# A change to a kernel

A Trainium2 kernel in Tile for eight cores. Each change is traced through the code before it is run; then its result is given, and at the end why.

## The inputs

From the reference program:

~~~python
kernel_name = 'mk_prb_d1_jaxref_r8_148c53'
~~~

The reference program's inputs, by name, type and shape, before any split over the cores:

~~~text
L0_attn_x: bfloat16 [8, 256, 256]
L0_attn_w_qkv: bfloat16 [768, 256]
L0_attn_b_qkv: bfloat16 [768]
L0_attn_w_o: bfloat16 [256, 256]
L0_attn_b_o: bfloat16 [256]
L0_ffn_gate_w: bfloat16 [64, 256]
L0_ffn_w_gate_up: bfloat16 [64, 352, 256]
L0_ffn_w_down: bfloat16 [64, 256, 176]
L0_ffn_ws_gate_up: bfloat16 [704, 256]
L0_ffn_ws_down: bfloat16 [256, 352]
~~~

## The kernel

This version passes the check below.

~~~python
import concourse.bass as bass
from concourse import mybir
BF = mybir.dt.bfloat16
F32 = mybir.dt.float32
ALU = mybir.AluOpType
AF = mybir.ActivationFunctionType
ET = mybir.EngineType
GROUPS = [list(range(8))]
C = 48
NSL = 8 * C
BIG = 3.0e38
def input_shard_spec():
    ax = ("core_a", "core_b", "hbm")
    return {
        "L0_attn_x": (ax, None, None),
        "L0_ffn_w_gate_up": (ax, None, None),
        "L0_ffn_w_down": (ax, None, None),
    }
def kernel(tc, ins, outs):
    from contextlib import ExitStack
    with ExitStack() as st:
        sb = st.enter_context(tc.tile_pool(name="sb", bufs=1))
        wk = st.enter_context(tc.tile_pool(name="wk", bufs=3))
        pt = st.enter_context(tc.tile_pool(name="pt", bufs=2, space=bass.MemoryType.PSUM))
        ps = st.enter_context(tc.tile_pool(name="ps", bufs=5, space=bass.MemoryType.PSUM))
        pa = st.enter_context(tc.tile_pool(name="pa", bufs=1, space=bass.MemoryType.PSUM))
        Kern(tc, ins, outs[0], sb, wk, pt, ps, pa).run()
class Kern:
    def __init__(self, tc, ins, out, sb, wk, pt, ps, pa):
        self.tc, self.nc, self.ins, self.out = tc, tc.nc, ins, out
        self.sb, self.wk, self.pt, self.ps, self.pa = sb, wk, pt, ps, pa
    def f(self):
        return self.ps.tile([128, 512], F32, name="psb", tag="b")
    def b(self):
        return self.pt.tile([128, 1024], BF, name="ptb", tag="t")
    def cp(self, eng, o, i):
        if eng is self.nc.scalar:
            eng.copy(o, i)
        else:
            eng.tensor_copy(o, i)
    def tile(self, shape, dt, name):
        return self.sb.tile(shape, dt, name=name)
    def loads(self):
        nc, ins, tile = self.nc, self.ins, self.tile
        S, A = nc.sync, nc.scalar
        self.x = tile([128, 2, 256], BF, "x")
        S.dma_start(out=self.x[:], in_=ins["L0_attn_x"].rearrange("o (t p) f -> p (o t) f", p=128))
        self.gw = tile([64, 256], BF, "gw")
        A.dma_start(out=self.gw[:], in_=ins["L0_ffn_gate_w"][:, :])
        self.wqkv = tile([128, 6, 256], BF, "wqkv")
        wq = ins["L0_attn_w_qkv"].rearrange("(t p) f -> p t f", p=128)
        S.dma_start(out=self.wqkv[:, 0:4], in_=wq[:, 0:4])
        wgu, wd = ins["L0_ffn_w_gate_up"], ins["L0_ffn_w_down"]
        self.wguA = tile([128, 8, 2, 256], BF, "wguA")
        self.wguB = tile([112, 8, 256], BF, "wguB")
        nc.gpsimd.memset(self.wguB[32:64], 0.0)
        self.wdn = tile([128, 8, 2, 176], BF, "wdn")
        bq = ins["L0_attn_b_qkv"]
        self.bqk16 = tile([128, 4], BF, "bqk16")
        def wpair(ep):
            e2 = slice(2 * ep, 2 * ep + 2)
            for u in range(2):
                S.dma_start(out=self.wguA[:, e2, u], in_=wgu[e2, 176 * u:176 * u + 128, :].rearrange("e p f -> p e f"))
            for u in range(2):
                S.dma_start(out=self.wguB[64 * u:64 * u + 48, e2],
                            in_=wgu[e2, 176 * u + 128:176 * u + 176, :].rearrange("e p f -> p e f"))
            S.dma_start(out=self.wdn[:, e2], in_=wd[e2].rearrange("e (p i) f -> p e i f", i=2))
        S.dma_start(out=self.bqk16[:], in_=bq[0:512].rearrange("(t p) -> p t", p=128))
        S.dma_start(out=self.wqkv[:, 4:6], in_=wq[:, 4:6])
        self.bv = tile([128, 256], BF, "bv")
        S.dma_start(out=self.bv[:], in_=bq[512:768].rearrange("(o f) -> o f", o=1).broadcast_to([128, 256]))
        wpair(0)
        self.wo = tile([128, 2, 256], BF, "wo")
        wpair(1)
        S.dma_start(out=self.wo[:], in_=ins["L0_attn_w_o"].rearrange("(p i) f -> p i f", i=2))
        wpair(2)
        wpair(3)
        self.wsg = tile([128, 6, 256], BF, "wsg")
        wsg = ins["L0_ffn_ws_gate_up"]
        S.dma_start(out=self.wsg[:, 0:5], in_=wsg[0:640].rearrange("(t p) f -> p t f", p=128))
        S.dma_start(out=self.wsg[0:64, 5], in_=wsg[640:704])
        self.wsd = tile([128, 2, 352], BF, "wsd")
        S.dma_start(out=self.wsd[:], in_=ins["L0_ffn_ws_down"].rearrange("(p i) f -> p i f", i=2))
        self.bo = tile([128, 256], BF, "bo")
        S.dma_start(out=self.bo[:], in_=ins["L0_attn_b_o"].rearrange("(o f) -> o f", o=1).broadcast_to([128, 256]))
    def consts(self):
        nc, tile = self.nc, self.tile
        P, V = nc.gpsimd, nc.vector
        self.ones = tile([128, 128], BF, "ones")
        V.memset(self.ones[:], 1.0)
        self.wz = tile([128, 512], BF, "wz")
        V.memset(self.wz[:], 0.0)
        self.ident = tile([128, 128], BF, "ident")
        P.affine_select(out=self.ident[:], in_=self.ones[:], compare_op=ALU.is_equal, fill=0.0, base=0,
                        pattern=[[-1, 128]], channel_multiplier=1)
        self.mhalf = tile([128, 2], F32, "mhalf")
        V.memset(self.mhalf[:], -0.5)
        self.Lx = tile([128, 2, 66], F32, "Lx")
        V.memset(self.Lx[:, :, 64:66], BIG)
        self.tri = tile([128, 128], BF, "tri")
        P.affine_select(out=self.tri[:], in_=self.ones[:], compare_op=ALU.is_gt, fill=0.0, base=0,
                        pattern=[[1, 128]], channel_multiplier=-1)
        self.vaug = tile([128, 2, 16, 17], BF, "vaug")
        V.memset(self.vaug[:, :, :, 16:17], 1.0)
    def consts2(self):
        nc, tile = self.nc, self.tile
        P = nc.gpsimd
        self.iota = tile([128, 2, 32, 8], BF, "iota")
        P.iota(self.iota[:, 0], pattern=[[1, 32], [0, 8]], base=-64, channel_multiplier=0,
               allow_small_or_imprecise_dtypes=True)
        P.iota(self.iota[:, 1], pattern=[[-1, 32], [0, 8]], base=-33, channel_multiplier=0,
               allow_small_or_imprecise_dtypes=True)
        pid = tile([128, 2], mybir.dt.int32, "pid")
        P.iota(pid[:], pattern=[[16, 2]], base=0, channel_multiplier=1)
        pm = tile([128, 2], mybir.dt.int32, "pmi")
        self.nc.vector.tensor_scalar(pm[:], pid[:], 16, None, ALU.bitwise_and)
        self.par = tile([128, 2], F32, "par")
        self.nc.vector.tensor_scalar(self.par[:], pm[:], 1.0 / 16.0, None, ALU.mult)
        self.thr = tile([128, 3, 64], F32, "thr")
        P.memset(self.thr[:, 0:2], 32.0)
        P.memset(self.thr[:, 2], float(C))
    def route_a(self):
        nc, tile = self.nc, self.tile
        V, A, P, T = nc.vector, nc.scalar, nc.gpsimd, nc.tensor
        warm = self.f()
        for _ in range(4):
            T.matmul(warm[:], self.ones[:], self.wz[:], start=True, stop=True)
        p1 = self.b()
        for h in range(2):
            for t in range(2):
                T.transpose(p1[:, h * 256 + t * 128:h * 256 + t * 128 + 128], self.x[:, t, h * 128:h * 128 + 128],
                            self.ident[:])
        xT = tile([128, 2, 256], BF, "xT")
        A.copy(xT[:], p1[:, 0:512].rearrange("p (a b) -> p a b", a=2))
        for h in range(2):
            T.transpose(p1[:, 512 + h * 64:512 + h * 64 + 64], self.gw[:, h * 128:h * 128 + 128], self.ident[0:64, 0:64])
        gwT = tile([128, 2, 64], BF, "gwT")
        V.tensor_copy(gwT[:], p1[:, 512:640].rearrange("p (a b) -> p a b", a=2))
        self.pl = pl = self.f()
        for h in range(2):
            T.matmul(pl[:, 128:192], self.ones[:], gwT[:, h], start=(h == 0), stop=(h == 1))
        for t in range(2):
            for h in range(2):
                T.matmul(pl[:, t * 64:t * 64 + 64], xT[:, h, t * 128:t * 128 + 128], gwT[:, h],
                         start=(h == 0), stop=(h == 1))
        st6 = tile([128, 2, 6], F32, "st6")
        mv = tile([128, 2, 2], F32, "mv")
        for t in range(2):
            V.bn_stats(st6[:, t], self.x[:, t])
        for t in range(2):
            V.bn_aggr(mv[:, t], st6[:, t])
        var2 = tile([128, 2], F32, "var2")
        V.tensor_scalar(var2[:], mv[:, :, 1], 1e-5, None, ALU.add)
        self.rstd = rstd = tile([128, 2], F32, "rstd")
        P.tensor_tensor(rstd[:], var2[:], self.mhalf[:], ALU.pow)
        self.nm = nm = tile([128, 2], F32, "nm")
        V.tensor_scalar(nm[:], mv[:, :, 0], -1.0, None, ALU.mult)
        self.sg = sg = tile([128, 64], F32, "sgs")
        V.tensor_copy(sg[:], pl[:, 128:192])
        self.v8 = v8 = tile([128, 2, 8], F32, "v8")
        for t in range(2):
            V.scalar_tensor_tensor(self.Lx[:, t, 0:64], sg[:], nm[:, t:t + 1], pl[:, t * 64:t * 64 + 64], ALU.mult, ALU.add)
            V.max(v8[:, t], self.Lx[:, t, 0:64])
        self.vm = vm = tile([128, 2], F32, "vm")
        V.tensor_copy(vm[:], v8[:, :, 0])
        V.memset(v8[:, :, 6:8], BIG)
        rep = tile([128, 2, 66], F32, "rep")
        for t in range(2):
            V.match_replace(rep[:, t], v8[:, t], self.Lx[:, t], -BIG)
        self.M = M = tile([128, 2, 64], BF, "M")
        V.tensor_tensor(M[:], rep[:, :, 0:64], self.Lx[:, :, 0:64], ALU.not_equal)
        nmr = tile([128, 2], F32, "nmr")
        V.tensor_tensor(nmr[:], nm[:], rstd[:], ALU.mult)
        self.xn = xn = tile([128, 2, 256], BF, "xn")
        for t in range(2):
            A.activation(xn[:, t], self.x[:, t], AF.Identity, bias=nmr[:, t:t + 1], scale=rstd[:, t:t + 1])
    def route_b(self):
        nc, tile = self.nc, self.tile
        V, A, P, T = nc.vector, nc.scalar, nc.gpsimd, nc.tensor
        M = self.M
        self.pp = pp = self.f()
        T.matmul(pp[:, 0:128], self.tri[:], M[:].rearrange("p t e -> p (t e)"), start=True, stop=True)
        T.matmul(pp[:, 128:256], self.ones[:], M[:].rearrange("p t e -> p (t e)"), start=True, stop=True)
        for t in range(2):
            T.matmul(pp[:, 256:320], self.ones[:], M[:, t], start=(t == 0), stop=(t == 1))
        self.posm = posm = tile([128, 2, 8, 8], BF, "posm")
        for t in range(2):
            V.scalar_tensor_tensor(posm[:, t].rearrange("p j d -> p d j"),
                                   pp[:, t * 64:t * 64 + 64].rearrange("p (d j) -> p d j", d=8),
                                   -64.0, M[:, t].rearrange("p (d j) -> p d j", d=8), ALU.add, ALU.mult)
        self.S = tile([128, 2, 8, 32, 8], BF, "S")
        self.Sw = tile([128, 2, 8, 32, 8], BF, "Sw")
    def onehot(self, jp, eng):
        js = slice(2 * jp, 2 * jp + 2)
        for t in range(2):
            eng.tensor_tensor(self.S[:, t, js], self.posm[:, t, js].unsqueeze(2).broadcast_to([128, 2, 32, 8]),
                              self.iota[:, t].unsqueeze(1).broadcast_to([128, 2, 32, 8]), ALU.is_equal)
    def onehot_w(self, jp, eng):
        js = slice(2 * jp, 2 * jp + 2)
        for t in range(2):
            eng.tensor_tensor(self.Sw[:, t, js], self.S[:, t, js],
                              self.W[:, t, js].unsqueeze(2).broadcast_to([128, 2, 32, 8]), ALU.mult)
    def weights(self):
        nc, tile = self.nc, self.tile
        V, A = nc.vector, nc.scalar
        E = tile([128, 2, 64], F32, "E")
        Z = tile([128, 2], F32, "Z")
        sm = tile([128, 2], F32, "sm")
        nb = tile([128, 2], F32, "nb")
        EM = tile([128, 2, 64], F32, "EM")
        V.scalar_tensor_tensor(nb[:], self.vm[:], -1.0, self.rstd[:], ALU.mult, ALU.mult)
        for t in range(2):
            A.activation(E[:, t], self.Lx[:, t, 0:64], AF.Exp, bias=nb[:, t:t + 1], scale=self.rstd[:, t:t + 1],
                         accum_out=Z[:, t:t + 1])
        over = tile([128, 3, 64], F32, "over")
        V.tensor_tensor(over[:], self.pp[:, 128:320].rearrange("p (a b) -> p a b", a=3), self.thr[:], ALU.is_gt)
        self.ovf = tile([128, 1], F32, "ovf")
        V.reduce_max(self.ovf[:], over[:].rearrange("p a b -> p (a b)"), axis=mybir.AxisListType.X)
        for t in range(2):
            V.scalar_tensor_tensor(EM[:, t], E[:, t], 0.0, self.M[:, t], ALU.add, ALU.mult, accum_out=sm[:, t:t + 1])
        den = tile([128, 2], F32, "den")
        V.scalar_tensor_tensor(den[:], Z[:], 1e-20, sm[:], ALU.mult, ALU.add)
        self.rden = tile([128, 2], F32, "rden")
        V.reciprocal(self.rden[:], den[:])
        self.W = tile([128, 2, 8, 8], BF, "W")
        for t in range(2):
            V.tensor_scalar(self.W[:, t].rearrange("p j d -> p d j"), EM[:, t].rearrange("p (d j) -> p d j", d=8),
                            self.rden[:, t:t + 1], None, ALU.mult)
    def gather(self, jp, cc, engs):
        T = self.nc.tensor
        for jj in range(2):
            j = 2 * jp + jj
            for h in range(2):
                pg = self.f()
                for t in range(2):
                    T.matmul(pg[:, t * 128:t * 128 + 256], self.xn[:, t, h * 128:h * 128 + 128],
                             self.S[:, t, j].rearrange("p c d -> p (c d)"), start=(t == 0), stop=(t == 1),
                             skip_group_check=True)
                self.cp(engs[2 * jj + h], self.xs[:, jp, :, h, jj, :].rearrange("p d c -> p c d"),
                        pg[:, 0:NSL].rearrange("p (c d) -> p c d", c=C))
        inc = cc.remote_dma_broadcast_einops(
            self.xr[:, jp].rearrange("p r h j c -> p r (h j c)"), self.xs[:, jp].rearrange("p d h j c -> p d (h j c)"),
            remote_sem=cc.sems[jp], rearrange="R p S f -> S p R f")
        cc.wait_inc(cc.sems[jp], inc, acquire=[self.xr[:, jp]])
    def qkv_w(self, part):
        T, V = self.nc.tensor, self.nc.vector
        if part == 0:
            self.wqkT = self.tile([128, 2, 512], BF, "wqkT")
            self.wvT = self.tile([128, 2, 256], BF, "wvT")
            p1 = self.b()
            for h in range(2):
                for e in range(4):
                    T.transpose(p1[:, h * 512 + e * 128:h * 512 + e * 128 + 128], self.wqkv[:, e, h * 128:h * 128 + 128],
                                self.ident[:])
            V.tensor_copy(self.wqkT[:].rearrange("p a b -> p (a b)"), p1[:])
        else:
            p1 = self.b()
            for h in range(2):
                for e in range(2):
                    T.transpose(p1[:, h * 256 + e * 128:h * 256 + e * 128 + 128],
                                self.wqkv[:, 4 + e, h * 128:h * 128 + 128], self.ident[:])
            V.tensor_copy(self.wvT[:].rearrange("p a b -> p (a b)"), p1[:, 0:512])
    def xn_t(self):
        T, V = self.nc.tensor, self.nc.vector
        p1 = self.b()
        for h in range(2):
            for t in range(2):
                T.transpose(p1[:, h * 256 + t * 128:h * 256 + t * 128 + 128], self.xn[:, t, h * 128:h * 128 + 128],
                            self.ident[:])
        self.xnT = self.tile([128, 2, 256], BF, "xnT")
        V.tensor_copy(self.xnT[:], p1[:, 0:512].rearrange("p (a b) -> p a b", a=2))
    def qk_prep(self):
        V = self.nc.vector
        self.bqk = self.tile([128, 4], F32, "bqk")
        V.tensor_copy(self.bqk[:], self.bqk16[:])
        self.qT = self.tile([128, 2, 2, 256], BF, "qT")
        self.kT = self.tile([128, 2, 256], BF, "kT")
    def qk(self, g):
        T, V = self.nc.tensor, self.nc.vector
        pq = self.f()
        for w in range(2):
            c0 = w * 256 + g * 128
            for h in range(2):
                T.matmul(pq[:, w * 256:w * 256 + 256], self.wqkT[:, h, c0:c0 + 128], self.xnT[:, h],
                         start=(h == 0), stop=(h == 1))
        V.tensor_scalar(self.kT[:, g], pq[:, 256:512], self.bqk[:, 2 + g:3 + g], None, ALU.add)
        for par in range(2):
            V.tensor_scalar(self.qT[:, par, g], pq[:, 0:256], self.bqk[:, g:g + 1], self.par[:, 1 - par:2 - par],
                            ALU.add, ALU.mult)
    def vproj(self):
        T, V = self.nc.tensor, self.nc.vector
        for t in range(2):
            pv = self.f()
            for h in range(2):
                T.matmul(pv[:, 0:256], self.xnT[:, h, t * 128:t * 128 + 128], self.wvT[:, h], start=(h == 0), stop=(h == 1))
            V.tensor_tensor(self.vaug[:, t, :, 0:16], pv[:, 0:256].rearrange("p (g d) -> p g d", d=16),
                            self.bv[:].rearrange("p (g d) -> p g d", d=16), ALU.add)
    def scores(self, g, par):
        T, A = self.nc.tensor, self.nc.scalar
        if g == 0 and par == 0:
            self.probs = self.tile([128, 16, 2, 256], BF, "probs")
        sps = [self.f() for _ in range(4)]
        for k in range(2):
            for i in range(4):
                r = slice(32 * i, 32 * i + 32)
                T.matmul(sps[i][:, k * 256:k * 256 + 256], self.kT[r, g, k * 128:k * 128 + 128], self.qT[r, par, g, :],
                         start=True, stop=True)
        for i in range(4):
            A.activation(self.probs[:, 8 * g + 2 * i + par].rearrange("p k q -> p (k q)"), sps[i][:], AF.Exp, scale=0.25)
    def pv(self):
        T, V = self.nc.tensor, self.nc.vector
        self.at = at = self.tile([128, 2, 16, 16], BF, "at")
        for q in range(2):
            po = self.f()
            for g in range(16):
                for k in range(2):
                    T.matmul(po[:, g * 17:g * 17 + 17], self.probs[:, g, k, q * 128:q * 128 + 128], self.vaug[:, k, g],
                             start=(k == 0), stop=(k == 1))
            rec = self.wk.tile([128, 16], F32, name="rec")
            pov = po[:, 0:272].rearrange("p (g d) -> p g d", d=17)
            V.reciprocal(rec[:], pov[:, :, 16])
            V.tensor_tensor(at[:, q], pov[:, :, 0:16], rec[:].unsqueeze(2).broadcast_to([128, 16, 16]), ALU.mult)
    def attn_out(self):
        T, V = self.nc.tensor, self.nc.vector
        woT = self.tile([128, 2, 256], BF, "woT")
        p1 = self.b()
        for k in range(2):
            for o in range(2):
                T.transpose(p1[:, k * 256 + o * 128:k * 256 + o * 128 + 128], self.wo[:, o, k * 128:k * 128 + 128], self.ident[:])
        V.tensor_copy(woT[:], p1[:, 0:512].rearrange("p (a b) -> p a b", a=2))
        atT = self.tile([128, 2, 256], BF, "atT")
        p1 = self.b()
        for k in range(2):
            for q in range(2):
                T.transpose(p1[:, k * 256 + q * 128:k * 256 + q * 128 + 128],
                            self.at[:, q].rearrange("p g d -> p (g d)")[:, k * 128:k * 128 + 128], self.ident[:])
        V.tensor_copy(atT[:], p1[:, 0:512].rearrange("p (a b) -> p a b", a=2))
        self.acc = acc = self.pa.tile([128, 2, 2, 128], F32, name="acc")
        for t in range(2):
            T.matmul(acc[:, t], self.ident[:], self.x[:, t].rearrange("p (q i) -> p i q", i=2),
                     start=(t == 0), stop=False, skip_group_check=True)
        for t in range(2):
            for k in range(2):
                T.matmul(acc[:, t].rearrange("p a b -> p (a b)"), atT[:, k, t * 128:t * 128 + 128], woT[:, k],
                         start=False, stop=False, skip_group_check=True)
    def exp_w(self, e, ea, eb):
        T = self.nc.tensor
        p1 = self.b()
        for h in range(2):
            for u in range(2):
                T.transpose(p1[:, h * 384 + u * 128:h * 384 + u * 128 + 128], self.wguA[:, e, u, h * 128:h * 128 + 128],
                            self.ident[:])
            T.transpose(p1[:, h * 384 + 256:h * 384 + 368], self.wguB[:, e, h * 128:h * 128 + 128], self.ident[0:112, 0:112])
        self.cp(ea, self.wguT[:, e, :, 0:368], p1[:, 0:768].rearrange("p (a b) -> p a b", a=2)[:, :, 0:368])
        p1 = self.b()
        for i in range(2):
            T.transpose(p1[:, i * 128:i * 128 + 128], self.wdn[:, e, i, 0:128], self.ident[:])
            T.transpose(p1[0:48, 256 + i * 128:256 + i * 128 + 128], self.wdn[:, e, i, 128:176], self.ident[:])
        self.cp(eb, self.wdT[:, e, 0], p1[:, 0:256])
        self.cp(eb, self.wdT[0:48, e, 1], p1[0:48, 256:512])
    def shared_w(self):
        T, V = self.nc.tensor, self.nc.vector
        self.wsgT = self.tile([128, 2, 704], BF, "wsgT")
        for h in range(2):
            p1 = self.b()
            for e in range(6):
                n = 128 if e < 5 else 64
                T.transpose(p1[:, e * 128:e * 128 + n], self.wsg[0:n, e, h * 128:h * 128 + 128], self.ident[0:n, 0:n])
            V.tensor_copy(self.wsgT[:, h], p1[:, 0:704])
        self.wsdT = self.tile([128, 3, 256], BF, "wsdT")
        p1 = self.b()
        for m in range(3):
            n = 128 if m < 2 else 96
            for i in range(2):
                T.transpose(p1[0:n, m * 256 + i * 128:m * 256 + i * 128 + 128], self.wsd[:, i, m * 128:m * 128 + n], self.ident[:])
        V.tensor_copy(self.wsdT[:, 0:2], p1[:, 0:512].rearrange("p (a b) -> p a b", a=2))
        V.tensor_copy(self.wsdT[0:96, 2], p1[0:96, 512:768])
    def shared(self):
        T, V, A = self.nc.tensor, self.nc.vector, self.nc.scalar
        acts = self.tile([128, 3, 256], BF, "acts")
        for m in range(3):
            n = 128 if m < 2 else 96
            pm = self.f()
            for u in range(2):
                for h in range(2):
                    c0 = u * 352 + m * 128
                    T.matmul(pm[0:n, u * 256:u * 256 + 256], self.wsgT[:, h, c0:c0 + n], self.xnT[:, h],
                             start=(h == 0), stop=(h == 1))
            sil = self.wk.tile([128, NSL], BF, name="sil")
            A.activation(sil[0:n, 0:256], pm[0:n, 0:256], AF.Silu)
            V.tensor_tensor(acts[0:n, m], sil[0:n, 0:256], pm[0:n, 256:512], ALU.mult)
        for t in range(2):
            for m in range(3):
                n = 128 if m < 2 else 96
                T.matmul(self.acc[:, t].rearrange("p a b -> p (a b)"), acts[0:n, m, t * 128:t * 128 + 128], self.wsdT[0:n, m],
                         start=False, stop=False, skip_group_check=True)
    def comb_t(self, j):
        T, V = self.nc.tensor, self.nc.vector
        p1 = self.b()
        for t in range(2):
            for k in range(2):
                T.transpose(p1[:, (t * 2 + k) * 128:(t * 2 + k) * 128 + 128],
                            self.Sw[:, t, j].rearrange("p c d -> p (c d)")[:, k * 128:k * 128 + 128], self.ident[:])
        V.tensor_copy(self.G[:, j].rearrange("p t k m -> p (t k m)"), p1[:, 0:512])
    def scatter(self, j):
        T = self.nc.tensor
        for t in range(2):
            for k in range(2):
                T.matmul(self.acc[:, t].rearrange("p a b -> p (a b)"), self.G[:, j, t, k], self.yr[:, j, t + k],
                         start=False, stop=(j == 7 and k == 1), skip_group_check=True)
    def expert(self, j, cc):
        T, V, A = self.nc.tensor, self.nc.vector, self.nc.scalar
        jp, jj = j // 2, j % 2
        pgs = [self.f() for _ in range(3)]
        for m in (0, 2, 1):
            n = 128 if m < 2 else 112
            for h in range(2):
                T.matmul(pgs[m][0:n, 0:NSL], self.wguT[:, j, h, m * 128:m * 128 + n], self.xr[:, jp, :, h, jj, :],
                         start=(h == 0), stop=(h == 1))
        wk = self.wk
        s0 = wk.tile([128, NSL], BF, name="sil")
        s1 = wk.tile([128, NSL], BF, name="sil1")
        a0 = wk.tile([128, C, 8], BF, name="a0")
        a1 = wk.tile([128, C, 8], BF, name="a1")
        A.activation(s0[:], pgs[0][:, 0:NSL], AF.Silu)
        A.activation(s1[0:48], pgs[2][0:48, 0:NSL], AF.Silu)
        V.tensor_tensor(a1[0:48], s1[0:48].rearrange("p (r c) -> p c r", r=8),
                        pgs[2][64:112, 0:NSL].rearrange("p (r c) -> p c r", r=8), ALU.mult)
        V.tensor_tensor(a0[:], s0[:].rearrange("p (r c) -> p c r", r=8),
                        pgs[1][:, 0:NSL].rearrange("p (r c) -> p c r", r=8), ALU.mult)
        return a0, a1
    def down(self, j, a, cc):
        T, V, A = self.nc.tensor, self.nc.vector, self.nc.scalar
        a0f = a[0][:].rearrange("p c r -> p (c r)")
        a1f = a[1][:].rearrange("p c r -> p (c r)")
        for k0, n, eng in ((0, 2, A), (2, 1, V)):
            py = self.f()
            for k in range(k0, k0 + n):
                o = py[:, (k - k0) * 256:(k - k0) * 256 + 256]
                T.matmul(o, a0f[:, k * 128:k * 128 + 128], self.wdT[:, j, 0], start=True, stop=False)
                T.matmul(o, a1f[0:48, k * 128:k * 128 + 128], self.wdT[0:48, j, 1], start=False, stop=True)
            self.cp(eng, self.ys[:, j, k0:k0 + n].rearrange("p a b -> p (a b)"), py[:, 0:n * 256])
        inc = cc.remote_dma_broadcast_einops(
            self.yr[:, j].rearrange("p k h -> p (k h)"), self.ys[:, j].rearrange("p k h -> p (k h)"),
            remote_sem=cc.sems[4 + j], rearrange="R (c S) f -> S (c R) f", sizes={"c": 16})
        cc.wait_inc(cc.sems[4 + j], inc, acquire=[self.yr[:, j]])
    def run(self):
        tc, nc, tile = self.tc, self.nc, self.tile
        V, A, P = nc.vector, nc.scalar, nc.gpsimd
        self.loads()
        self.consts()
        self.xs = tile([128, 4, 8, 2, 2, C], BF, "xs")
        self.xr = tile([128, 4, 8, 2, 2, C], BF, "xr")
        self.ys = tile([128, 8, 3, 256], BF, "ys")
        self.yr = tile([128, 8, 3, 256], BF, "yr")
        fin = [tile([128, 256], BF, "fin%d" % t) for t in range(2)]
        every = [tile([128, 8, 256], BF, "every%d" % t) for t in range(2)]
        self.wguT = tile([128, 8, 2, 384], BF, "wguT")
        self.wdT = tile([128, 8, 2, 256], BF, "wdT")
        self.G = tile([128, 8, 2, 2, 128], BF, "G")
        with tc.collective(replica_groups=GROUPS, sems=14,
                           shared_outs=[self.xr[:], self.yr[:], every[0][:], every[1][:]]) as cc:
            with tc.manual_schedule(engines={ET.PE}):
                self.consts2()
                self.route_a()
                self.qkv_w(0)
                self.xn_t()
                self.qk_prep()
                self.qk(0)
                self.qk(1)
                self.route_b()
                self.onehot(0, V)
                self.scores(0, 0)
                self.exp_w(0, V, V)
                self.gather(0, cc, (V, V, V, V))
                self.onehot(1, V)
                self.scores(0, 1)
                self.qkv_w(1)
                self.vproj()
                self.weights()
                self.gather(1, cc, (V, V, V, V))
                self.exp_w(1, V, V)
                self.onehot(2, V)
                self.scores(1, 0)
                self.exp_w(2, V, V)
                self.onehot(3, V)
                self.scores(1, 1)
                self.gather(2, cc, (V, A, V, A))
                self.exp_w(3, V, V)
                self.gather(3, cc, (V, A, V, A))
                self.pv()
                self.shared_w()
                self.attn_out()
                self.shared()
                for jp in range(4):
                    self.onehot_w(jp, P)
                pend = None
                for j in range(8):
                    if j + 4 < 8:
                        self.exp_w(j + 4, V, A)
                    a = self.expert(j, cc)
                    if pend is not None:
                        self.down(pend[0], pend[1], cc)
                    pend = (j, a)
                    self.comb_t(j)
                    if j >= 3:
                        self.scatter(j - 3)
                self.down(7, pend[1], cc)
                for j in (5, 6, 7):
                    self.scatter(j)
            o = self.out.rearrange("b (t p) f -> t p b f", p=128)
            for t in range(2):
                V.tensor_tensor(fin[t][:].rearrange("p (q i) -> p i q", i=2), self.acc[:, t],
                                self.bo[:].rearrange("p (q i) -> p i q", i=2), ALU.add)
                inc = cc.remote_dma_broadcast_einops(every[t][:], fin[t][:], remote_sem=cc.sems[12 + t],
                                                     repeat="R p f -> S p R f")
                cc.wait_inc(cc.sems[12 + t], inc, acquire=[every[t][:]])
                nc.sync.dma_start(out=o[t], in_=every[t][:])
~~~

## The check

Each version is built for the chip and then run in the instruction-level simulator with its race detector on. The run must end, and the outputs must be finite and agree with the reference within bounds. A version can fail by a data race, a semaphore race, a deadlock, NaN or inf, wrong values, a read of memory that it has not written, or a refusal by the build. The simulator fills memory that was never written with NaN and refuses most reads of bytes that still belong to an earlier tile. Tile gives a tile its slot at its first write; tiles of one tag take their slots in the order in which the code first writes them, while other ready work may be reordered; a deadlock over slots is found when the kernel is built.

## Change 1, to the kernel above

~~~diff
--- before.py
+++ after.py
@@ -13,8 +13,6 @@
     ax = ("core_a", "core_b", "hbm")
     return {
         "L0_attn_x": (ax, None, None),
-        "L0_ffn_w_gate_up": (ax, None, None),
-        "L0_ffn_w_down": (ax, None, None),
     }
 def kernel(tc, ins, outs):
     from contextlib import ExitStack
@@ -49,40 +47,41 @@
         A.dma_start(out=self.gw[:], in_=ins["L0_ffn_gate_w"][:, :])
         self.wqkv = tile([128, 6, 256], BF, "wqkv")
         wq = ins["L0_attn_w_qkv"].rearrange("(t p) f -> p t f", p=128)
-        S.dma_start(out=self.wqkv[:, 0:4], in_=wq[:, 0:4])
-        wgu, wd = ins["L0_ffn_w_gate_up"], ins["L0_ffn_w_down"]
-        self.wguA = tile([128, 8, 2, 256], BF, "wguA")
-        self.wguB = tile([112, 8, 256], BF, "wguB")
-        nc.gpsimd.memset(self.wguB[32:64], 0.0)
-        self.wdn = tile([128, 8, 2, 176], BF, "wdn")
+        S.dma_start(out=self.wqkv[:], in_=wq)
         bq = ins["L0_attn_b_qkv"]
         self.bqk16 = tile([128, 4], BF, "bqk16")
-        def wpair(ep):
-            e2 = slice(2 * ep, 2 * ep + 2)
-            for u in range(2):
-                S.dma_start(out=self.wguA[:, e2, u], in_=wgu[e2, 176 * u:176 * u + 128, :].rearrange("e p f -> p e f"))
-            for u in range(2):
-                S.dma_start(out=self.wguB[64 * u:64 * u + 48, e2],
-                            in_=wgu[e2, 176 * u + 128:176 * u + 176, :].rearrange("e p f -> p e f"))
-            S.dma_start(out=self.wdn[:, e2], in_=wd[e2].rearrange("e (p i) f -> p e i f", i=2))
-        S.dma_start(out=self.bqk16[:], in_=bq[0:512].rearrange("(t p) -> p t", p=128))
-        S.dma_start(out=self.wqkv[:, 4:6], in_=wq[:, 4:6])
-        self.bv = tile([128, 256], BF, "bv")
-        S.dma_start(out=self.bv[:], in_=bq[512:768].rearrange("(o f) -> o f", o=1).broadcast_to([128, 256]))
-        wpair(0)
-        self.wo = tile([128, 2, 256], BF, "wo")
-        wpair(1)
-        S.dma_start(out=self.wo[:], in_=ins["L0_attn_w_o"].rearrange("(p i) f -> p i f", i=2))
-        wpair(2)
-        wpair(3)
+        A.dma_start(out=self.bqk16[:], in_=bq[0:512].rearrange("(t p) -> p t", p=128))
+        self.wgu = ins["L0_ffn_w_gate_up"].rearrange("e (u r) f -> r e u f", u=2)
+        self.wd = ins["L0_ffn_w_down"].rearrange("e (p i) f -> p e i f", i=2)
+        self.wguA = tile([112, 8, 2, 256], BF, "wguA")
+        self.wguB = tile([128, 8, 256], BF, "wguB")
+        self.wdn = tile([128, 8, 2, 176], BF, "wdn")
+        base = S.partition_id() * 8
+        for ep in range(4):
+            self.load_pair(base, ep)
+            if ep == 0:
+                self.bv = tile([128, 256], BF, "bv")
+                S.dma_start(out=self.bv[:], in_=bq[512:768].rearrange("(o f) -> o f", o=1).broadcast_to([128, 256]))
+            if ep == 1:
+                self.wo = tile([128, 2, 256], BF, "wo")
+                S.dma_start(out=self.wo[:], in_=ins["L0_attn_w_o"].rearrange("(p i) f -> p i f", i=2))
         self.wsg = tile([128, 6, 256], BF, "wsg")
         wsg = ins["L0_ffn_ws_gate_up"]
         S.dma_start(out=self.wsg[:, 0:5], in_=wsg[0:640].rearrange("(t p) f -> p t f", p=128))
-        S.dma_start(out=self.wsg[0:64, 5], in_=wsg[640:704])
+        S.dma_start(out=self.wsg[:, 5], in_=wsg[576:704])
         self.wsd = tile([128, 2, 352], BF, "wsd")
         S.dma_start(out=self.wsd[:], in_=ins["L0_ffn_ws_down"].rearrange("(p i) f -> p i f", i=2))
         self.bo = tile([128, 256], BF, "bo")
         S.dma_start(out=self.bo[:], in_=ins["L0_attn_b_o"].rearrange("(o f) -> o f", o=1).broadcast_to([128, 256]))
+    def load_pair(self, base, ep):
+        S = self.nc.sync
+        e2 = slice(2 * ep, 2 * ep + 2)
+        src = bass.ds(base + 2 * ep, 2)
+        for u in range(2):
+            S.dma_start(out=self.wguA[:, e2, u], in_=self.wgu[0:112, src, u])
+        for u in range(2):
+            S.dma_start(out=self.wguB[64 * u:64 * u + 64, e2], in_=self.wgu[112:176, src, u])
+        S.dma_start(out=self.wdn[:, e2], in_=self.wd[:, src])
     def consts(self):
         nc, tile = self.nc, self.tile
         P, V = nc.gpsimd, nc.vector
@@ -105,6 +104,9 @@
     def consts2(self):
         nc, tile = self.nc, self.tile
         P = nc.gpsimd
+        self.a1 = [tile([128, C, 8], BF, "a1_%d" % i) for i in range(3)]
+        for a1 in self.a1:
+            P.memset(a1[0:64], 0.0)
         self.iota = tile([128, 2, 32, 8], BF, "iota")
         P.iota(self.iota[:, 0], pattern=[[1, 32], [0, 8]], base=-64, channel_multiplier=0,
                allow_small_or_imprecise_dtypes=True)
@@ -222,10 +224,15 @@
         V.scalar_tensor_tensor(den[:], Z[:], 1e-20, sm[:], ALU.mult, ALU.add)
         self.rden = tile([128, 2], F32, "rden")
         V.reciprocal(self.rden[:], den[:])
+        ok = tile([128, 1], F32, "ok")
+        V.tensor_scalar(ok[:], self.ovf[:], -1.0, 1.0, ALU.mult, ALU.add)
+        rok = tile([128, 2], F32, "rok")
+        V.tensor_scalar(rok[:], self.rden[:], ok[:, 0:1], None, ALU.mult)
+        self.EM = EM
         self.W = tile([128, 2, 8, 8], BF, "W")
         for t in range(2):
             V.tensor_scalar(self.W[:, t].rearrange("p j d -> p d j"), EM[:, t].rearrange("p (d j) -> p d j", d=8),
-                            self.rden[:, t:t + 1], None, ALU.mult)
+                            rok[:, t:t + 1], None, ALU.mult)
     def gather(self, jp, cc, engs):
         T = self.nc.tensor
         for jj in range(2):
@@ -268,25 +275,28 @@
                 T.transpose(p1[:, h * 256 + t * 128:h * 256 + t * 128 + 128], self.xn[:, t, h * 128:h * 128 + 128],
                             self.ident[:])
         self.xnT = self.tile([128, 2, 256], BF, "xnT")
-        V.tensor_copy(self.xnT[:], p1[:, 0:512].rearrange("p (a b) -> p a b", a=2))
+        self.nc.scalar.copy(self.xnT[:], p1[:, 0:512].rearrange("p (a b) -> p a b", a=2))
     def qk_prep(self):
         V = self.nc.vector
         self.bqk = self.tile([128, 4], F32, "bqk")
         V.tensor_copy(self.bqk[:], self.bqk16[:])
+        self.bqm = self.tile([128, 2, 2], F32, "bqm")
+        for par in range(2):
+            V.tensor_scalar(self.bqm[:, par], self.bqk[:, 0:2], self.par[:, 1 - par:2 - par], None, ALU.mult)
         self.qT = self.tile([128, 2, 2, 256], BF, "qT")
         self.kT = self.tile([128, 2, 256], BF, "kT")
     def qk(self, g):
-        T, V = self.nc.tensor, self.nc.vector
+        T, A = self.nc.tensor, self.nc.scalar
         pq = self.f()
         for w in range(2):
             c0 = w * 256 + g * 128
             for h in range(2):
                 T.matmul(pq[:, w * 256:w * 256 + 256], self.wqkT[:, h, c0:c0 + 128], self.xnT[:, h],
                          start=(h == 0), stop=(h == 1))
-        V.tensor_scalar(self.kT[:, g], pq[:, 256:512], self.bqk[:, 2 + g:3 + g], None, ALU.add)
+        A.activation(self.kT[:, g], pq[:, 256:512], AF.Identity, bias=self.bqk[:, 2 + g:3 + g])
         for par in range(2):
-            V.tensor_scalar(self.qT[:, par, g], pq[:, 0:256], self.bqk[:, g:g + 1], self.par[:, 1 - par:2 - par],
-                            ALU.add, ALU.mult)
+            A.activation(self.qT[:, par, g], pq[:, 0:256], AF.Identity, bias=self.bqm[:, par, g:g + 1],
+                         scale=self.par[:, 1 - par:2 - par])
     def vproj(self):
         T, V = self.nc.tensor, self.nc.vector
         for t in range(2):
@@ -310,6 +320,7 @@
     def pv(self):
         T, V = self.nc.tensor, self.nc.vector
         self.at = at = self.tile([128, 2, 16, 16], BF, "at")
+        self.bad = self.tile([128, 3], F32, "bad")
         for q in range(2):
             po = self.f()
             for g in range(16):
@@ -320,6 +331,85 @@
             pov = po[:, 0:272].rearrange("p (g d) -> p g d", d=17)
             V.reciprocal(rec[:], pov[:, :, 16])
             V.tensor_tensor(at[:, q], pov[:, :, 0:16], rec[:].unsqueeze(2).broadcast_to([128, 16, 16]), ALU.mult)
+            lo = self.wk.tile([128, 16], F32, name="lo")
+            V.tensor_scalar(lo[:], pov[:, :, 16], 1e-30, None, ALU.is_lt)
+            V.scalar_tensor_tensor(lo[:], pov[:, :, 16], 1e30, lo[:], ALU.is_gt, ALU.add, accum_out=self.bad[:, q:q + 1])
+    def flag(self):
+        nc, V, T = self.nc, self.nc.vector, self.nc.tensor
+        V.tensor_copy(self.bad[:, 2:3], self.ovf[:])
+        fb = self.tile([128, 1], BF, "flagb")
+        fs = self.tile([128, 1], F32, "flags")
+        V.reduce_sum(fs[:], self.bad[:], axis=mybir.AxisListType.X)
+        V.tensor_scalar(fb[:], fs[:], 1.0, None, ALU.min)
+        pf = self.f()
+        T.matmul(pf[:, 0:1], self.ones[:], fb[:], start=True, stop=True)
+        fi = self.tile([128, 1], mybir.dt.int32, "flagi")
+        V.tensor_scalar(fi[:], pf[:, 0:1], 1.0, None, ALU.min)
+        self.reg = nc.values_load(fi[0:1, 0:1], min_val=0, max_val=1)
+    def fallback(self):
+        tc, nc = self.tc, self.nc
+        T, V, A, S = nc.tensor, nc.vector, nc.scalar, nc.sync
+        wk, tile = self.wk, self.tile
+        for hd in range(16):
+            g, i, par = hd // 8, (hd % 8) // 2, hd % 2
+            r = slice(32 * i, 32 * i + 32)
+            for q in range(2):
+                ss = self.f()
+                T.matmul(ss[:, 0:256], self.qT[r, par, g, q * 128:q * 128 + 128], self.kT[r, g, :], start=True, stop=True)
+                mx = wk.tile([128, 1], F32, name="fmx")
+                V.reduce_max(mx[:], ss[:, 0:256], axis=mybir.AxisListType.X)
+                V.tensor_scalar(mx[:], mx[:], -0.25, None, ALU.mult)
+                pr = wk.tile([128, 256], BF, name="fpr")
+                A.activation(pr[:], ss[:, 0:256], AF.Exp, scale=0.25, bias=mx[:, 0:1])
+                pp = self.b()
+                for k in range(2):
+                    T.transpose(pp[:, k * 128:k * 128 + 128], pr[:, k * 128:k * 128 + 128], self.ident[:])
+                pT = wk.tile([128, 256], BF, name="fpT")
+                V.tensor_copy(pT[:], pp[:, 0:256])
+                po = self.f()
+                for k in range(2):
+                    T.matmul(po[:, 0:17], pT[:, k * 128:k * 128 + 128], self.vaug[:, k, hd], start=(k == 0), stop=(k == 1))
+                rc = wk.tile([128, 1], F32, name="frc")
+                V.reciprocal(rc[:], po[:, 16:17])
+                V.tensor_scalar(self.at[:, q, hd], po[:, 0:16], rc[:, 0:1], None, ALU.mult)
+        Wd = tile([128, 2, 64], F32, "Wd")
+        rd = tile([128, 2], F32, "rd")
+        V.tensor_scalar(rd[:], self.rden[:], self.ovf[:, 0:1], None, ALU.mult)
+        for t in range(2):
+            V.tensor_scalar(Wd[:, t], self.EM[:, t], rd[:, t:t + 1], None, ALU.mult)
+        with tc.For_i(0, 64) as e:
+            wA = wk.tile([112, 2, 256], BF, name="fwA")
+            wB = wk.tile([128, 256], BF, name="fwB")
+            wD = wk.tile([128, 2, 176], BF, name="fwD")
+            for u in range(2):
+                S.dma_start(out=wA[:, u], in_=self.wgu[0:112, bass.ds(e, 1), u])
+                S.dma_start(out=wB[64 * u:64 * u + 64], in_=self.wgu[112:176, bass.ds(e, 1), u])
+            S.dma_start(out=wD[:], in_=self.wd[:, bass.ds(e, 1)])
+            gT = wk.tile([128, 2, 352], BF, name="fgT")
+            dT = wk.tile([128, 2, 256], BF, name="fdT")
+            self.w_trans(wA[:], wB[:], wD[:], gT[:].rearrange("p a b -> p (a b)"), dT[:].rearrange("p a b -> p (a b)"), V, V)
+            wc = wk.tile([128, 2, 1], F32, name="fwc")
+            V.tensor_copy(wc[:], Wd[:, :, bass.ds(e, 1)])
+            pgs = [self.f() for _ in range(3)]
+            for m in range(3):
+                c0, n = 112 * m, 112 if m < 2 else 128
+                for h in range(2):
+                    T.matmul(pgs[m][0:n, 0:256], gT[:, h, c0:c0 + n], self.xnT[:, h], start=(h == 0), stop=(h == 1))
+            s0 = wk.tile([128, 256], BF, name="fs0")
+            s1 = wk.tile([128, 256], BF, name="fs1")
+            a0 = wk.tile([128, 256], BF, name="fa0")
+            a1 = wk.tile([128, 256], BF, name="fa1")
+            A.activation(s0[0:112], pgs[0][0:112, 0:256], AF.Silu)
+            A.activation(s1[64:128], pgs[2][0:64, 0:256], AF.Silu)
+            V.memset(a1[0:64], 0.0)
+            V.tensor_tensor(a0[0:112], s0[0:112], pgs[1][0:112, 0:256], ALU.mult)
+            V.tensor_tensor(a1[64:128], s1[64:128], pgs[2][64:128, 0:256], ALU.mult)
+            for t in range(2):
+                py = self.f()
+                T.matmul(py[:, 0:256], a0[0:112, t * 128:t * 128 + 128], dT[0:112, 0], start=True, stop=False)
+                T.matmul(py[:, 0:256], a1[:, t * 128:t * 128 + 128], dT[:, 1], start=False, stop=True)
+                ex = self.extra[:, t].rearrange("p a b -> p (a b)")
+                V.scalar_tensor_tensor(ex, py[:, 0:256], wc[:, t, 0:1], ex, ALU.mult, ALU.add)
     def attn_out(self):
         T, V = self.nc.tensor, self.nc.vector
         woT = self.tile([128, 2, 256], BF, "woT")
@@ -343,29 +433,31 @@
             for k in range(2):
                 T.matmul(acc[:, t].rearrange("p a b -> p (a b)"), atT[:, k, t * 128:t * 128 + 128], woT[:, k],
                          start=False, stop=False, skip_group_check=True)
-    def exp_w(self, e, ea, eb):
+    def w_trans(self, wA, wB, wD, oG, oD, ea, eb):
         T = self.nc.tensor
         p1 = self.b()
         for h in range(2):
             for u in range(2):
-                T.transpose(p1[:, h * 384 + u * 128:h * 384 + u * 128 + 128], self.wguA[:, e, u, h * 128:h * 128 + 128],
-                            self.ident[:])
-            T.transpose(p1[:, h * 384 + 256:h * 384 + 368], self.wguB[:, e, h * 128:h * 128 + 128], self.ident[0:112, 0:112])
-        self.cp(ea, self.wguT[:, e, :, 0:368], p1[:, 0:768].rearrange("p (a b) -> p a b", a=2)[:, :, 0:368])
-        p1 = self.b()
-        for i in range(2):
-            T.transpose(p1[:, i * 128:i * 128 + 128], self.wdn[:, e, i, 0:128], self.ident[:])
-            T.transpose(p1[0:48, 256 + i * 128:256 + i * 128 + 128], self.wdn[:, e, i, 128:176], self.ident[:])
-        self.cp(eb, self.wdT[:, e, 0], p1[:, 0:256])
-        self.cp(eb, self.wdT[0:48, e, 1], p1[0:48, 256:512])
+                T.transpose(p1[:, h * 352 + u * 112:h * 352 + u * 112 + 112], wA[:, u, h * 128:h * 128 + 128],
+                            self.ident[0:112, 0:112])
+            T.transpose(p1[:, h * 352 + 224:h * 352 + 352], wB[:, h * 128:h * 128 + 128], self.ident[:])
+        self.cp(ea, oG, p1[:, 0:704])
+        p1 = self.b()
+        for k in range(2):
+            for i in range(2):
+                T.transpose(p1[:, k * 256 + i * 128:k * 256 + i * 128 + 128], wD[:, i, 48 * k:48 * k + 128], self.ident[:])
+        self.cp(eb, oD, p1[:, 0:512])
+    def exp_w(self, e, ea, eb):
+        self.w_trans(self.wguA[:, e], self.wguB[:, e], self.wdn[:, e], self.wguT[:, e].rearrange("p a b -> p (a b)"),
+                     self.wdT[:, e].rearrange("p a b -> p (a b)"), ea, eb)
     def shared_w(self):
         T, V = self.nc.tensor, self.nc.vector
         self.wsgT = self.tile([128, 2, 704], BF, "wsgT")
         for h in range(2):
             p1 = self.b()
             for e in range(6):
-                n = 128 if e < 5 else 64
-                T.transpose(p1[:, e * 128:e * 128 + n], self.wsg[0:n, e, h * 128:h * 128 + 128], self.ident[0:n, 0:n])
+                c0 = 128 * e if e < 5 else 576
+                T.transpose(p1[:, c0:c0 + 128], self.wsg[:, e, h * 128:h * 128 + 128], self.ident[:])
             V.tensor_copy(self.wsgT[:, h], p1[:, 0:704])
         self.wsdT = self.tile([128, 3, 256], BF, "wsdT")
         p1 = self.b()
@@ -413,21 +505,21 @@
         jp, jj = j // 2, j % 2
         pgs = [self.f() for _ in range(3)]
         for m in (0, 2, 1):
-            n = 128 if m < 2 else 112
+            c0, n = 112 * m, 112 if m < 2 else 128
             for h in range(2):
-                T.matmul(pgs[m][0:n, 0:NSL], self.wguT[:, j, h, m * 128:m * 128 + n], self.xr[:, jp, :, h, jj, :],
+                T.matmul(pgs[m][0:n, 0:NSL], self.wguT[:, j, h, c0:c0 + n], self.xr[:, jp, :, h, jj, :],
                          start=(h == 0), stop=(h == 1))
         wk = self.wk
         s0 = wk.tile([128, NSL], BF, name="sil")
         s1 = wk.tile([128, NSL], BF, name="sil1")
         a0 = wk.tile([128, C, 8], BF, name="a0")
-        a1 = wk.tile([128, C, 8], BF, name="a1")
-        A.activation(s0[:], pgs[0][:, 0:NSL], AF.Silu)
-        A.activation(s1[0:48], pgs[2][0:48, 0:NSL], AF.Silu)
-        V.tensor_tensor(a1[0:48], s1[0:48].rearrange("p (r c) -> p c r", r=8),
-                        pgs[2][64:112, 0:NSL].rearrange("p (r c) -> p c r", r=8), ALU.mult)
-        V.tensor_tensor(a0[:], s0[:].rearrange("p (r c) -> p c r", r=8),
-                        pgs[1][:, 0:NSL].rearrange("p (r c) -> p c r", r=8), ALU.mult)
+        a1 = self.a1[j % 3]
+        A.activation(s0[0:112], pgs[0][0:112, 0:NSL], AF.Silu)
+        A.activation(s1[64:128], pgs[2][0:64, 0:NSL], AF.Silu)
+        V.tensor_tensor(a0[0:112], s0[0:112].rearrange("p (r c) -> p c r", r=8),
+                        pgs[1][0:112, 0:NSL].rearrange("p (r c) -> p c r", r=8), ALU.mult)
+        V.tensor_tensor(a1[64:128], s1[64:128].rearrange("p (r c) -> p c r", r=8),
+                        pgs[2][64:128, 0:NSL].rearrange("p (r c) -> p c r", r=8), ALU.mult)
         return a0, a1
     def down(self, j, a, cc):
         T, V, A = self.nc.tensor, self.nc.vector, self.nc.scalar
@@ -437,8 +529,8 @@
             py = self.f()
             for k in range(k0, k0 + n):
                 o = py[:, (k - k0) * 256:(k - k0) * 256 + 256]
-                T.matmul(o, a0f[:, k * 128:k * 128 + 128], self.wdT[:, j, 0], start=True, stop=False)
-                T.matmul(o, a1f[0:48, k * 128:k * 128 + 128], self.wdT[0:48, j, 1], start=False, stop=True)
+                T.matmul(o, a0f[0:112, k * 128:k * 128 + 128], self.wdT[0:112, j, 0], start=True, stop=False)
+                T.matmul(o, a1f[:, k * 128:k * 128 + 128], self.wdT[:, j, 1], start=False, stop=True)
             self.cp(eng, self.ys[:, j, k0:k0 + n].rearrange("p a b -> p (a b)"), py[:, 0:n * 256])
         inc = cc.remote_dma_broadcast_einops(
             self.yr[:, j].rearrange("p k h -> p (k h)"), self.ys[:, j].rearrange("p k h -> p (k h)"),
@@ -455,64 +547,87 @@
         self.yr = tile([128, 8, 3, 256], BF, "yr")
         fin = [tile([128, 256], BF, "fin%d" % t) for t in range(2)]
         every = [tile([128, 8, 256], BF, "every%d" % t) for t in range(2)]
-        self.wguT = tile([128, 8, 2, 384], BF, "wguT")
+        self.wguT = tile([128, 8, 2, 352], BF, "wguT")
         self.wdT = tile([128, 8, 2, 256], BF, "wdT")
         self.G = tile([128, 8, 2, 2, 128], BF, "G")
         with tc.collective(replica_groups=GROUPS, sems=14,
                            shared_outs=[self.xr[:], self.yr[:], every[0][:], every[1][:]]) as cc:
             with tc.manual_schedule(engines={ET.PE}):
-                self.consts2()
                 self.route_a()
                 self.qkv_w(0)
                 self.xn_t()
+                self.consts2()
                 self.qk_prep()
-                self.qk(0)
-                self.qk(1)
                 self.route_b()
                 self.onehot(0, V)
+                self.qk(0)
+                self.exp_w(0, V, V)
+                self.qk(1)
+                self.gather(0, cc, (V, A, V, A))
                 self.scores(0, 0)
-                self.exp_w(0, V, V)
-                self.gather(0, cc, (V, V, V, V))
                 self.onehot(1, V)
                 self.scores(0, 1)
+                self.gather(1, cc, (V, V, V, V))
+                self.exp_w(1, V, V)
+                self.weights()
+                self.scores(1, 0)
                 self.qkv_w(1)
                 self.vproj()
-                self.weights()
-                self.gather(1, cc, (V, V, V, V))
-                self.exp_w(1, V, V)
-                self.onehot(2, V)
-                self.scores(1, 0)
-                self.exp_w(2, V, V)
-                self.onehot(3, V)
                 self.scores(1, 1)
-                self.gather(2, cc, (V, A, V, A))
-                self.exp_w(3, V, V)
-                self.gather(3, cc, (V, A, V, A))
-                self.pv()
-                self.shared_w()
-                self.attn_out()
-                self.shared()
                 for jp in range(4):
                     self.onehot_w(jp, P)
-                pend = None
-                for j in range(8):
-                    if j + 4 < 8:
-                        self.exp_w(j + 4, V, A)
-                    a = self.expert(j, cc)
-                    if pend is not None:
-                        self.down(pend[0], pend[1], cc)
-                    pend = (j, a)
+                self.onehot(2, V)
+                self.gather(2, cc, (V, V, V, V))
+                self.exp_w(2, V, V)
+                a0 = self.expert(0, cc)
+                self.onehot(3, V)
+                self.pv()
+                self.gather(3, cc, (V, A, V, A))
+                self.flag()
+                self.down(0, a0, cc)
+                self.comb_t(0)
+                self.exp_w(3, V, V)
+                a1 = self.expert(1, cc)
+                self.shared_w()
+                self.down(1, a1, cc)
+                self.comb_t(1)
+                self.exp_w(4, V, A)
+                self.init_extra()
+            with tc.If(self.reg > 0):
+                self.fallback()
+            with tc.manual_schedule(engines={ET.PE}):
+                a2 = self.expert(2, cc)
+                self.attn_out()
+                self.scatter(0)
+                self.down(2, a2, cc)
+                self.comb_t(2)
+                self.exp_w(5, V, A)
+                a3 = self.expert(3, cc)
+                self.shared()
+                self.down(3, a3, cc)
+                self.scatter(1)
+                self.exp_w(6, V, A)
+                a = self.expert(4, cc)
+                self.comb_t(3)
+                self.comb_t(4)
+                self.exp_w(7, V, A)
+                for j in (5, 6, 7):
+                    a_ = self.expert(j, cc)
+                    self.down(j - 1, a, cc)
+                    a = a_
                     self.comb_t(j)
-                    if j >= 3:
-                        self.scatter(j - 3)
-                self.down(7, pend[1], cc)
+                    self.scatter(j - 3)
+                self.down(7, a, cc)
                 for j in (5, 6, 7):
                     self.scatter(j)
             o = self.out.rearrange("b (t p) f -> t p b f", p=128)
             for t in range(2):
-                V.tensor_tensor(fin[t][:].rearrange("p (q i) -> p i q", i=2), self.acc[:, t],
-                                self.bo[:].rearrange("p (q i) -> p i q", i=2), ALU.add)
+                V.tensor_tensor(fin[t][:].rearrange("p (q i) -> p i q", i=2), self.acc[:, t], self.extra[:, t], ALU.add)
                 inc = cc.remote_dma_broadcast_einops(every[t][:], fin[t][:], remote_sem=cc.sems[12 + t],
                                                      repeat="R p f -> S p R f")
                 cc.wait_inc(cc.sems[12 + t], inc, acquire=[every[t][:]])
                 nc.sync.dma_start(out=o[t], in_=every[t][:])
+    def init_extra(self):
+        self.extra = self.tile([128, 2, 2, 128], F32, "extra")
+        for t in range(2):
+            self.nc.gpsimd.tensor_copy(self.extra[:, t], self.bo[:].rearrange("p (q i) -> p i q", i=2))
~~~

### Trace

1. The diff, hunk by hunk.
 - `input_shard_spec`: the two expert tensors are no longer sharded.
 - `loads`: `wguA` becomes [112,8,2,256] and `wguB` [128,8,256]. Sources are indexed by `base = S.partition_id() * 8`. `wsg[:, 5]` is filled from rows 576:704.
 - `consts2`: three `a1_i` tiles, with rows 0:64 zeroed.
 - `weights`: `ok`, `rok`, and `self.EM` kept.
 - `xn_t`, `qk`, `qk_prep`: evacuations move to ScalarE; `bqm` is new.
 - `pv`, `flag`, `fallback`: `bad`, a register, a conditional body and new `wk` tags.
 - `w_trans`, `exp_w`: 112/128 splits instead of 128/48; `shared_w`: six blocks of 128, the last from 576.
 - `expert`, `down`: 112-row `a0`, 128-row `a1`.
 - `run`: a new order, an `If` between two PE-scheduled blocks, and `extra` in place of `bo` at the end.

2. Expert loads. With 352 rows and `u=2`, `r` has 176 values. `self.wgu[0:112, src, u]` is [112,2,256], matching `wguA[:, e2, u]`. `self.wgu[112:176, src, u]` is [64,2,256], matching `wguB[64 * u:64 * u + 64, e2]`. For ep=0 the experts are base..base+1, and for ep=3 base+6..base+7, so eight per core are covered. Shapes agree.

3. `w_trans`. For h=0 the columns are 0:112, 112:224 and 224:352; for h=1 they are 352:464, 464:576 and 576:704. `p1[:, 0:704]` is therefore fully written on 128 partitions and occupies 1408 bytes of a 2 KiB bank. The down half writes columns 0:512 in four blocks of 128. Each copy reads only written bytes.

4. Does the overlapped down projection count rows twice? Block k=1 holds down columns 48:176, so contraction row 64 is column 112. `P.memset(a1[0:64], 0.0)` zeroes rows 0:63, and `V.tensor_tensor(a1[64:128], ...)` writes the rest. Rows 0:111 come from `a0[0:112]`. The result is 176 distinct rows, each counted once.

5. `A.activation(s1[64:128], pgs[2][0:64, 0:NSL], AF.Silu)` takes gate rows 112:176 to partitions 64:128. The product with `pgs[2][64:128]` takes the matching up rows. One operand is in PSUM, which the Trainium skill's PSUM page allows for VectorE. `a1_0` is reused at j=3 under tracked dependencies.

6. `shared_w`: c0 is 0, 128, ..., 512, then 576. Columns 576:640 are written twice with the same rows, on one in-order engine. `wsg[:, 5]` covers all 128 partitions. Values agree.

7. Query evacuation: `scale=self.par[...]` with `bias=self.bqm[...]` gives par·q + par·b, equal to the earlier (q+b)·par. `consts2` precedes `qk_prep`, so `par` exists first.

8. PSUM slots: 5 `b` + 2 `t` + 1 `acc` = 8 banks. `pp` stays live until `over` in `weights`. That read needs only `pp` and `thr`, so no PE instruction queued behind it is required, and VectorE may take it early. No cycle appears.

9. Space, in bytes per partition with small tiles rounded to 32. Loads 29088, constants through `vaug` 3456, `a1` to `thr` 4192, `route_a` 3680, `posm`/`S`/`Sw` 16640, `weights` 2304, attention tiles through `at` and `bad` 24672, flag and fallback `sb` tiles 640, `woT`/`atT` 2048, shared weights 5888, `xs`/`xr`/`ys`/`yr` 49152, `fin`/`every` 9216, `wguT`/`wdT`/`G` 27648, `extra` 2048. The sum is 180672. `wk` holds 10272 × 3 = 30816. The total is 211488 against about 208 KiB. It fits by about 1,300 bytes, provided nothing else unprinted is reserved.

10. `weights`: `ok = 1 - ovf`, so `rok` equals `rden` without overflow. `flag` reads `bad[:, 0:3]`; `pv` writes columns 0 and 1 by `accum_out`, and `V.tensor_copy(self.bad[:, 2:3], self.ovf[:])` writes column 2. Every byte has a writer before `reduce_sum`.

11. Is each part of `S` written before it is read in the new order? The writers are `self.onehot(jp, V)` and write `self.S[:, t, js]` with `js = slice(2 * jp, 2 * jp + 2)`. The readers are `gather` and `onehot_w`, the latter through `eng.tensor_tensor(self.Sw[:, t, js], self.S[:, t, js], ...)`. The new sequence has `onehot(0)`, `gather(0)`, `onehot(1)`, `gather(1)`, `weights`, `scores(1, 1)`, and then the retained lines `for jp in range(4): self.onehot_w(jp, P)`. Only afterwards come `self.onehot(2, V)` and, after `expert(0)`, `self.onehot(3, V)`.

12. Trips of that loop. For jp=0, `S[:, t, 0:2]` was written by `onehot(0)`. For jp=1, `S[:, t, 2:4]` was written by `onehot(1)`. For jp=2, `S[:, t, 4:6]` has no earlier writer in the code. For jp=3, `S[:, t, 6:8]` has none either. The old order placed all four `onehot` calls before the loop.

13. Could reordering rescue it? Dependencies are taken in program order, so `onehot(2)` is a write after the read in `onehot_w(2)` and must follow it. `S` has one slot with bufs=1 and no previous tile at its address. The GpSimd read for jp=2 thus meets never-written, NaN-filled bytes on every schedule. The product would reach `Sw`, `G` and the scatter for j=4..7.

14. Remaining order, briefly. The `scatter` calls run 0, 1, then 2, 3, 4 inside the loop, then 5, 6, 7, each after its `comb_t`. `attn_out` opens `acc` before `scatter(0)`. `init_extra` precedes the `If`. `every` and its semaphores 12 and 13 are unchanged.

15. Weighing: the space margin is narrow but sums under the limit, and the conditional body depends on a flag that ordinary data leaves at zero. The read in step 12 is certain on every schedule. The forecast is a read of memory never written, at `onehot_w(2, P)`, with NaN as its consequence if the read itself is let through.

Verdict before the run: it reads memory that it has not written, or goes out of bounds (chance of passing: 4 in 100).

### Result

The version read memory that it had not written, or went out of bounds.

~~~text
concourse.bass_interp.WorkerFailure: Worker process crashed during simulation: 1 (exit code 1), 2 (exit code 1), 7 (exit code 1)
Worker 1 raised RuntimeError: Attempt to read data for sbuf tensor S_290 (id: 66) accessed memory that's uninitialized
(The other workers' errors are in this exception's `raised`, and on stderr.)
~~~

## Trying a fix

Steps 11 to 13 found this fault. Worker 1's `S_290` is `self.S`; its uninitialized part is the slices that `onehot_w` reads for jp=2 and 3. A repair must put each `onehot_w(jp, P)` behind its own `onehot(jp, V)`; splitting the loop keeps jp=0 and 1 early.

~~~diff
--- before.py
+++ after.py
@@ -575,11 +575,13 @@
                 self.vproj()
                 self.scores(1, 1)
-                for jp in range(4):
+                for jp in range(2):
                     self.onehot_w(jp, P)
                 self.onehot(2, V)
+                self.onehot_w(2, P)
                 self.gather(2, cc, (V, V, V, V))
                 self.exp_w(2, V, V)
                 a0 = self.expert(0, cc)
                 self.onehot(3, V)
+                self.onehot_w(3, P)
                 self.pv()
                 self.gather(3, cc, (V, A, V, A))
~~~

Every slice of `S` now has a writer before both of its readers, and all four slices of `Sw` are written before `comb_t` reads them. No tile or semaphore is added, so space and counts stay as they built. The remaining risk is a fault the early stop hid: the register load and `If` inside the collective, the per-core expert offsets, or the new weight splits. The shapes and orders recounted there agree, so passing is likelier than not. Chance of passing: 80 in 100.

The patched version passed the check.

The run confirms that each slice of `S` now has its writer before `onehot_w`; the patched version was not run on a chip. The patch cures the fault. It gives up only the early place of `onehot_w` for jp 2 and 3, and keeps jp 0 and 1 where the change put them. The whole loop could also stand behind `onehot(3, V)`, still ahead of `comb_t(0)`. Neither added call was tested alone.

## Why change 1 failed

Program order decides the case: a read gets only what earlier code wrote, and a later write to the same bytes is ordered behind that read. Tile takes its dependencies from the order in which the code issues the accesses, and the check can fail a version for a read of memory that was never written, as it did here for the read of `S` in `onehot_w`. Before the change, all four `onehot` calls stood ahead of the loop. A chip would be harmed too (not run): `comb_t` and `scatter` for j=4 to 7 would carry products made from leftover bytes into `acc`.

The trace in hindsight. Steps 11 to 13 decided it, and they hold: the writers of `S` were listed against the trips of the retained loop.

Step 9's total of 211488 recounts correctly from the printed shapes, with small tiles rounded up to 32 bytes. Its proviso, that nothing else unprinted is reserved, was open; the patched version allocates the same tiles and passes, so the space doubt is closed. Step 8's finding that no slot cycle appears fits both orders, since both versions were built and reached the simulator.

Step 15's "ordinary data leaves at zero" rests on inputs that are not printed, so the passing run does not show that the body of `fallback` was executed.

To carry over. When a reorder moves a loop over slices of one tile, list for each trip the call that writes that slice, and check that it still comes earlier in program order; Tile orders a later write after the read and does not supply the missing data.
